# A change to a kernel

A Trainium2 kernel in raw Bass. Each change is traced through the code before it is run; then its result is given, and at the end why.

## The kernel

This version passes the check below. Parts that the changes do not touch are left out, as marked.

~~~python
from contextlib import ExitStack
import numpy as np
import concourse.bass as bass
import concourse.mybir as mybir
F32 = mybir.dt.float32
I32 = mybir.dt.int32
U32 = mybir.dt.uint32
BF16 = mybir.dt.bfloat16
F16 = mybir.dt.float16
ALU = mybir.AluOpType
ACT = mybir.ActivationFunctionType
AXX = mybir.AxisListType.X
ENG = mybir.EngineType
N = 3125
D = 256
T = 25
PT = 125
# ... lines 18 to 27 left out
    def n(self, count):
        assert 0 < count <= self.total, (count, self.total)
        return self.sem, self.base + count * self.step
# ... lines 31 to 43 left out
    def n(self, k):
        return self.marks[k % len(self.marks)].n(k // len(self.marks) + 1)
# ... lines 46 to 55 left out
class Kit:
    def __init__(self, nc, ctx, a, out):
        self.nc, self.ctx, self.a, self.out = nc, ctx, a, out
        self.n_sems = 0
        self.spare = {"sig": [], "dma": [], "gather": []}
        self.open = []
        self.every = []
        self.bank = [ctx.enter_context(nc.psum_tensor(f"bank{i}", [128, 512], F32)) for i in range(8)]
        self.met = self.semaphore("met")
        self.own_v = Own(self.semaphore("own_v"))
# ... lines 66 to 71 left out
        self.ident = self.cst[:, 0:128]
# ... lines 73 to 110 left out
    def sb(self, name, shape, dt=F32):
        return self.ctx.enter_context(self.nc.sbuf_tensor(name, shape, dt))
    def dram(self, name, shape, dt=F32):
        return self.nc.dram_tensor(name, shape, dt, kind="Internal").ap()
    def semaphore(self, name):
        self.n_sems += 1
        return self.ctx.enter_context(self.nc.semaphore(f"{name}_{self.n_sems}"))
    def W(self, cols, dt=F32):
        o = self.w_at
        self.w_at += cols
        assert self.w_at <= self.w_size, self.w_at
        x = self.big[:, o:o + cols]
        return x if dt is F32 else x.bitcast(dt)
# ... lines 124 to 129 left out
    def mark(self, total, step=1, keep=False, kind="sig"):
        spare = self.spare[kind]
        phys = spare.pop(0) if spare and not keep else [self.semaphore(kind), 0]
        m = Mark(phys[0], phys[1], total, step)
        phys[1] += total * step
        if not keep:
            self.open.append((kind, phys))
        self.every.append(m)
        return m
    def dma(self, total=1, keep=False, kind="dma", parts=1):
        return self.mark(total, 16 * parts, keep, kind)
    def ring(self, slots, total, kind="dma", keep=False, parts=1):
        return Ring([self.dma((total - r + slots - 1) // slots, keep, kind, parts) for r in range(min(slots, total))])
# ... lines 143 to 147 left out
        at = self.loads[self.n_loads % len(self.loads)]
# ... lines 149 to 161 left out
        _, vals = self.nc.values_load_multi_w_load_instructions(
            ap, engines=(etype,), min_val=0, max_val=hi,
            skip_runtime_bounds_check_because="tile numbers are sums of comparisons, bounded by the shapes")
# ... lines 165 to 176 left out
    def __init__(self, K, etype, table, hi, length=EP):
        self.K, self.etype, self.table, self.hi, self.length = K, etype, table, hi, length
# ... lines 179 to 182 left out
def ln_tile(K, v, t, src, last=None):
# ... lines 184 to 187 left out
    def __init__(self, K, fresh=False):
        self.K = K
        self.var, self.root = (K.mark(1) if fresh else None), K.mark(1)
    def scalar(self, a):
        K = self.K
# ... lines 193 to 197 left out
        K = self.K
# ... lines 199 to 201 left out
def ln_apply(K, v, t, o, src=None):
# ... lines 203 to 206 left out
        self.K, self.n, self.C, self.TP, self.wt, self.slot, self.row = K, n, C, TP, wt, slot, row
# ... lines 208 to 218 left out
        K, n, C, own = self.K, self.n, self.C, self.K.own_v
# ... lines 220 to 234 left out
        K, n, C, TP, own, b = self.K, self.n, self.C, self.TP, self.K.own_v, self.K.bank[7]
# ... lines 236 to 299 left out
        K, n, b = self.K, self.n, self.K.bank[7]
# ... lines 301 to 303 left out
class Rank:
    def __init__(self, K, oh, sc, x, al):
        self.K, self.oh, self.sc, self.x = K, oh, sc, x
# ... lines 307 to 313 left out
        self.totals, self.sums = K.mark(1, keep=True), K.mark(1, keep=True)
        self.begun, self.turned, self.compared, self.counted = (K.mark(1, keep=True) for _ in range(4))
    def ohw(self, i):
        return self.oh[:, i * EC:(i + 1) * EC]
    def windows(self, v, key):
        own = self.K.own_v
        kf, wf, lf, t1, i1 = self.kf, self.wf, self.lf, self.t1, self.i1
        v.tensor_copy(kf, key).then_inc(*own.up)
# ... lines 322 to 387 left out
    def turn_starts(self, p):
        K = self.K
        p.wait_ge(*self.begun.n(1))
        p.transpose(K.bank[7][0:T, 128:128 + T], self.tbe[0:T, 0:T], K.ident[0:T, 0:T]).then_inc(*self.turned.up)
    def past_starts(self, v):
        K = self.K
# ... lines 394 to 398 left out
        K = self.K
# ... lines 400 to 404 left out
class Sort:
# ... lines 406 to 410 left out
    def __init__(self, K):
        self.K = K
        W, g = K.W, K.g
# ... lines 414 to 418 left out
        self.at = K.w_at
# ... lines 420 to 439 left out
        self.ini_d, self.preset = K.dma(), K.mark(1)
# ... lines 441 to 449 left out
        self.tab, self.got = K.ring(4, T, parts=2), K.dma()
# ... lines 451 to 458 left out
        self.before, self.after = first, [c for _, c in sorted(rest)]
# ... lines 460 to 468 left out
        K, a = self.K, self.K.a
# ... lines 470 to 481 left out
        K = self.K
# ... lines 483 to 495 left out
        K, own, r = self.K, self.K.own_v, self.rank
# ... lines 497 to 602 left out
    def tensor(self, p):
        K, r = self.K, self.rank
# ... lines 605 to 609 left out
        for i in range(T):
            p.wait_ge(*self.spread.n(i + 1))
            m = p.matmul(K.bank[5][:, 0:EC], K.ident, self.x[:, i * EC:(i + 1) * EC], start=(i == 0), stop=(i == T - 1))
# ... lines 613 to 619 left out
        for e in range(self.NP):
# ... lines 621 to 630 left out
            if e % 10 == 7 and e // 10 < T:
# ... lines 632 to 635 left out
                p.transpose(K.bank[2 + t % 2][:, 0:PT], self.xn[t % 2][0:PT, 0:128], K.ident[0:PT, 0:PT])
                p.transpose(K.bank[2 + t % 2][:, 128:128 + PT], self.xn[t % 2][0:PT, 128:256], K.ident[0:PT, 0:PT]).then_inc(*self.flipped.up)
# ... lines 638 to 645 left out
    def scalar(self, a):
        K, r = self.K, self.rank
# ... lines 648 to 662 left out
        for e in range(self.NP):
            c = self.NS + e
            if not self.fused(e):
# ... lines 666 to 668 left out
                for b, half in enumerate((self.lo, self.hi)):
                    ins = a.activation(self.pl[e % self.RP][b], self.here[self.turn_at(e) % self.RH], ACT.Copy, scale=half[:, c:c + 1])
# ... lines 671 to 675 left out
    def turn_rows(self, a, t):
        K = self.K
# ... lines 678 to 680 left out
        a.activation(pair(self.xT[t % 2], PT), pair(K.bank[2 + t % 2], PT), ACT.Copy).then_inc(*self.turned.up)
    def keep_rows(self, a, t):
        K = self.K
# ... lines 684 to 686 left out
        a.activation(self.acc[0:PT, t * D:(t + 1) * D], K.bank[4 + t % 2][0:PT, 0:D], ACT.Copy, scale=K.dis[0:PT, t:t + 1]).then_inc(*self.stored.up)
    def gpsimd(self, g):
        K = self.K
# ... lines 690 to 702 left out
class SourceSort:
    def __init__(self, K, sort):
        self.K, self.sort = K, sort
        self.rank = Rank(K, sort.oh, sort.sc, sort.x[:, T * D:T * D + 2 * EC], K.W)
        self.ini = K.W(EP, I32)
        self.ini_s, self.preset, self.rows = K.dma(keep=True), K.mark(1, keep=True), K.mark(1, keep=True)
# ... lines 709 to 711 left out
        K = self.K
# ... lines 713 to 716 left out
        K, own, r = self.K, self.K.own_v, self.rank
# ... lines 718 to 769 left out
class SourceMoves:
# ... lines 771 to 773 left out
        self.K, self.rank = K, rank
        W = K.g
# ... lines 776 to 783 left out
        K, own, r = self.K, self.K.own_v, self.rank
# ... lines 785 to 801 left out
    def scalar(self, a):
        for e in range(self.N):
# ... lines 804 to 806 left out
            for b in range(2):
                ins = a.activation(self.pl[e % self.RP][b], self.here[e % self.RH], ACT.Copy, scale=self.half[b][:, e:e + 1])
            ins.then_inc(*self.scaled.up)
    def tensor(self, p, k):
        K, e = self.K, k - self.FIRST
# ... lines 812 to 818 left out
        K, own = self.K, self.K.own_v
# ... lines 820 to 824 left out
class SourceScatter:
    def __init__(self, K, sort):
        self.K, self.sort = K, sort
        self.first = SourceMoves.N
        self.sent = K.ring(4, EC - self.first, "gather", keep=True)
        self.done = self.first
    def gpsimd(self, g, count):
        K = self.K
# ... lines 833 to 845 left out
class EdgeRows:
    NB = 10
    REST = 128 * EP
    def __init__(self, K, sort):
        self.K, self.sort = K, sort
# ... lines 851 to 855 left out
        self.indexed, self.cleared, self.last = K.mark(1, keep=True), K.mark(1), K.dma()
        self.blank = K.ring(4, T, "gather", keep=True)
        self.got = K.ring(self.NB, EC, keep=True)
        self.put = K.ring(self.NB, EC, "gather", keep=True)
        self.g_done = self.s_done = 0
    def vector(self, v):
        K, own, r = self.K, self.K.own_v, self.sort.rank
# ... lines 863 to 888 left out
        K = self.K
# ... lines 890 to 897 left out
        K = self.K
# ... lines 899 to 904 left out
        K = self.K
# ... lines 906 to 918 left out
class Project:
    def __init__(self, K, n_stores, fresh=False):
        self.K = K
# ... lines 922 to 930 left out
    def transpose(self, p, t):
        K = self.K
        p.wait_ge(*self.normed.n(t + 1))
        if t >= 2:
            p.wait_ge(*self.turned.n(t - 1))
        p.transpose(K.bank[t % 2][:, 0:PT], self.xn[t % 2][0:PT, 0:128], K.ident[0:PT, 0:PT])
        p.transpose(K.bank[t % 2][:, 128:128 + PT], self.xn[t % 2][0:PT, 128:256], K.ident[0:PT, 0:PT]).then_inc(*self.flipped.up)
    def turn(self, a, t):
# ... lines 939 to 941 left out
        a.activation(pair(self.xT[t % 2], PT), pair(self.K.bank[t % 2], PT), ACT.Copy).then_inc(*self.turned.up)
# ... lines 943 to 954 left out
    def __init__(self, K, acc, edge_rows=None, beside=None, out=None):
        self.K, self.acc, self.edge_rows, self.beside, self.out = K, acc, edge_rows, beside, out
# ... lines 957 to 965 left out
        K = self.K
# ... lines 967 to 979 left out
        K, acc = self.K, self.acc
        at = Offsets(K, ENG.DVE, K.wiD, 24 * 256)
# ... lines 982 to 1030 left out
        self.K, self.acc, self.t_b = K, acc, t_b
# ... lines 1032 to 1037 left out
        K = self.K
# ... lines 1039 to 1046 left out
        K = self.K
# ... lines 1048 to 1052 left out
        K = self.K
# ... lines 1054 to 1066 left out
class Moe:
    def __init__(self, K, layer, E, top, F, NT, key, router, rbias, ecols, shared=False, post=None, side=None):
        self.K, self.layer, self.E, self.top, self.F, self.NT, self.ecols, self.shared = K, layer, E, top, F, NT, ecols, shared
        self.key, self.router, self.rbias, self.post, self.side = key, router, rbias, post, side
        g = K.g
        self.hc, self.nch, self.w2off, self.C = min(128, F), (F + 127) // 128, 2 * F, T * top
        C = self.C
        K.w_at, K.g_at = 0, 0
        self.w2 = self.nch * D
        self.RW, self.LH, self.LS, self.RT = (6, 2, 4, 3) if self.nch == 1 else (3, 1, 3, 3)
        self.w2s = K.W(E * self.w2)
# ... lines 1078 to 1084 left out
        self.n_w = (E + self.step - 1) // self.step
        self.every = max(1, (T - 1) // self.n_w)
        self.rw, self.rb, self.b1, self.b2 = g(2 * E), g(E), g(E * self.nch), g(D)
# ... lines 1088 to 1091 left out
        self.weights = K.dma(self.n_w, keep=True)
# ... lines 1093 to 1097 left out
        self.mk, self.mk2 = g(T * E), g(max(E, 8))
# ... lines 1099 to 1102 left out
        self.lg = g(T * E)
# ... lines 1104 to 1118 left out
        self.group = Group(K, E, C, 64, self.wt, g, self.si[0:PT, :], self.ri[0:PT, :])
# ... lines 1120 to 1129 left out
        if top == 2:
            self.gap, self.ratio = K.mark(1), K.mark(1)
        K.close()
        K.g_at = kept[1]
        self.nh = (F + 511) // 512
        self.nb = min(4, self.nch)
        self.RX, self.RB, self.RY2 = 6, 4, 4
        self.HB = 4 // self.nh
        self.xg, self.xgT = [g(D) for _ in range(self.RX)], [g(256) for _ in range(self.RT)]
        self.hT = [K.W(self.nch * 128) for _ in range(self.RT)]
        self.bsel = [g(8) for _ in range(self.RB)]
        self.ysb = [g(D) for _ in range(self.RY2)]
        self.rows_in = K.ring(self.RX, NT, "gather")
        self.w_in = K.ring(self.RW, NT)
        self.e_flip, self.e_turn, self.e_bias = K.mark(NT), K.mark(NT), K.mark(NT)
        self.e_hid, self.e_act = ([K.mark(NT) for _ in range(self.nh)] for _ in range(2))
        self.e_y, self.e_yc = K.mark(NT), K.mark(NT)
        if self.narrow:
            self.cleared = K.mark(1)
        self.y_out = K.ring(self.RY2, NT)
        if layer == 2:
# ... lines 1151 to 1156 stand in the diff
        self.RY = 4 * top
# ... lines 1158 to 1164 stand in the diff
            self.c_var, self.c_root, self.c_shift = (K.mark(T // 5) for _ in range(3))
        if layer == 0:
            self.table = K.W(T * D)
            self.c_norm, self.c_out = K.mark(T), K.ring(4, T, parts=2)
        if layer == 2:
            self.c_norm = K.mark(T)
        K.close()
    def shared_sync(self, s):
        load(s, self.t_ws, self.ws, self.K.a["L0_ws"])
    def scores_sync(self, s):
        K, a, E = self.K, self.K.a, self.E
        load(s, self.t_rw, self.rw, a[self.router])
        load(s, self.t_rb, self.rb[0:PT, :], a[self.rbias])
        load(s, self.t_b1, self.b1[0:self.hc, :], a[self.key + "b1"])
        load(s, self.t_b2, self.b2[0:E, :], a[self.key + "b2"])
        for t in range(T):
            s.wait_ge(*self.normed.n(t + 1))
            store_rows(s, K.tabA[t * PT:(t + 1) * PT, :], self.xn[t % self.RN][0:PT, :], self.x_out.up(t))
        for t in range(T - self.RN, T):
            s.wait_ge(*self.x_out.n(t))
    def weights_sync(self, s, i):
        lo, hi = i * self.step, min((i + 1) * self.step, self.E)
        s.dma_start(self.w2s[:, lo * self.w2:hi * self.w2].rearrange("p (e c) -> p e c", c=self.w2),
                    self.K.a[self.key + "w"].rearrange("p (e c) -> p e c", c=self.ecols)[:, lo:hi, self.w2off:]).then_inc(*self.weights.up)
# ... lines 1189 to 1193 left out
        K = self.K
# ... lines 1195 to 1204 left out
        K, own = self.K, self.K.own_v
# ... lines 1206 to 1211 left out
    def logit_rows(self, v, lo, hi):
        K, E, n = self.K, self.E, hi - lo
        lg = self.lg[0:PT, lo * E:hi * E].rearrange("p (t e) -> p t e", e=E)
# ... lines 1215 to 1217 left out
        v.tensor_tensor(lg, K.bank[6 + (lo > 0)][0:PT, 0:n * E].rearrange("p (t e) -> p t e", e=E),
                        self.rb[0:PT, :].unsqueeze(1).broadcast_to([PT, n, E]), ALU.add).then_inc(*K.own_v.up)
    def best(self, v, lo, hi):
        for t in range(lo, hi):
            v.max(out=self.m8[0:PT, 8 * t:8 * t + 8], in_=self.lg[0:PT, t * self.E:(t + 1) * self.E]).then_inc(*self.K.own_v.up)
    def best_at(self, v, lo, hi):
        for t in range(lo, hi):
            v.max_index(out=self.i8[0:PT, 8 * t:8 * t + 8], in_max=self.m8[0:PT, 8 * t:8 * t + 8],
                        in_values=self.lg[0:PT, t * self.E:(t + 1) * self.E]).then_inc(*self.K.own_v.up)
    def scores_flip(self, p, t):
        K, b = self.K, self.K.bank[t % 4]
# ... lines 1229 to 1231 left out
        p.transpose(b[:, 0:PT], self.xn[t % self.RN][0:PT, 0:128], K.ident[0:PT, 0:PT])
        p.transpose(b[:, 128:128 + PT], self.xn[t % self.RN][0:PT, 128:256], K.ident[0:PT, 0:PT]).then_inc(*self.flipped.up)
    def scores_tensor(self, p):
        K, E = self.K, self.E
# ... lines 1236 to 1238 left out
        for t in range(T):
            p.wait_ge(*self.turned.n(t + 1))
            self.logit_product(p, t, K.bank[6 + t // self.HALF], t % self.HALF * E, pair(self.xT[t % (1 + self.ahead)], PT))
            if t + self.ahead < T:
                self.scores_flip(p, t + self.ahead)
    def logit_product(self, p, t, b, at, xT):
        E = self.E
        for c in range(2):
            m = p.matmul(b[0:PT, at:at + E], xT[:, c, :], self.rw[:, c * E:(c + 1) * E], start=(c == 0), stop=(c == 1))
        m.then_inc(*self.logits.up)
    def scores_scalar(self, a):
        K = self.K
        self.stats.scalar(a)
        n = 1 + self.ahead
        for i in range(T):
# ... lines 1254 to 1256 left out
            a.activation(pair(self.xT[i % n], PT), pair(K.bank[i % 4], PT), ACT.Copy).then_inc(*self.turned.up)
# ... lines 1258 to 1260 left out
    def group_vector(self, v):
        K, own, top = self.K, self.K.own_v, self.top
        self.chosen(v)
        if top == 2:
            self.top_gap(v)
        if top == 2:
# ... lines 1267 to 1272 left out
    def chosen(self, v):
        K, own = self.K, self.K.own_v
        i83 = self.i8[0:PT, :].rearrange("p (t c) -> p t c", c=8)
        v.tensor_copy(self.ch[0:PT, :].rearrange("p (t k) -> p t k", k=self.top), i83[:, :, 0:self.top]).then_inc(*own.up)
# ... lines 1277 to 1289 left out
    def token_ones(self, v, c):
        K, pf, kf = self.K, self.group.pf, self.group.kf
# ... lines 1292 to 1295 left out
        v.tensor_scalar(ohk[0:PT, 0:64], self.iota16[0:PT, 0:64], kf[0:PT, c:c + 1], float(c // self.top), ALU.is_equal, ALU.mult)
# ... lines 1297 to 1315 left out
    def group_scalar(self, a):
        if self.top == 2:
# ... lines 1318 to 1326 left out
    def fused_sync(self, s):
        K, a, E = self.K, self.K.a, self.E
# ... lines 1329 to 1332 left out
        load(s, self.t_b1, self.b1[0:self.hc, :], a[self.key + "b1"])
        load(s, self.t_b2, self.b2[0:E, :], a[self.key + "b2"])
        for t in range(T):
            s.wait_ge(*self.hid[0].n(t + 1))
            i = t // self.every
            if t % self.every == 1 and i < self.n_w:
                lo, hi = i * self.step, min((i + 1) * self.step, E)
                s.dma_start(self.w2s[:, lo * self.w2:hi * self.w2].rearrange("p (e c) -> p e c", c=self.w2),
                            a[self.key + "w"].rearrange("p (e c) -> p e c", c=self.ecols)[:, lo:hi, self.w2off:]).then_inc(*self.weights.up)
# ... lines 1342 to 1351 left out
        K, own = self.K, self.K.own_v
# ... lines 1353 to 1366 left out
        K, own = self.K, self.K.own_v
# ... lines 1368 to 1398 left out
    def router_slot(self, p, n):
        K, E = self.K, self.E
        if n < T:
            p.wait_ge(*self.turned.n(n + 1))
            self.logit_product(p, n, K.bank[6], n * E, pair(self.xT[n], PT))
        if n + 2 < T:
            self.fused_flip(p, n + 2)
    def fused_flip(self, p, r):
        K, b = self.K, self.K.bank[0]
# ... lines 1408 to 1410 left out
        p.transpose(b[:, 0:PT], self.xn[r % 4][0:PT, 0:128], K.ident[0:PT, 0:PT])
        p.transpose(b[:, 128:128 + PT], self.xn[r % 4][0:PT, 128:256], K.ident[0:PT, 0:PT]).then_inc(*self.flipped.up)
# ... lines 1413 to 1466 left out
    def fused_turn(self, a, r):
        if r < T:
            a.wait_ge(*self.flipped.n(r + 1))
            a.activation(pair(self.xT[r], PT), pair(self.K.bank[0], PT), ACT.Copy).then_inc(*self.turned.up)
# ... lines 1471 to 1479 left out
    def expert_gpsimd(self, g):
        K = self.K
        for k in range(self.NT):
            if k >= self.RX:
                g.wait_ge(*self.e_flip.n(k - self.RX + 1))
            if self.shared and k >= 4:
                g.wait_ge(*self.e_hid[1].n(k - 3))
            g.indirect_dma_start(out=self.xg[k % self.RX], out_offset=None, in_=K.tabA, in_offset=row_index(self.tix, k)).then_inc(*self.rows_in.up(k))
            if self.shared and k >= 2:
                self.side.edges.gpsimd(g, 2)
                if k >= 6:
                    g.wait_ge(*self.e_y.n(k - 5))
                self.side.edges.gpsimd(g, 1 + k % 2)
                self.side.source.gpsimd(g, 1)
            elif self.side and k >= 2:
                self.side.gpsimd(g, 1)
            if self.layer == 2 and k % 8 == 7 and 23 <= k < 63:
                self.moved_rows(g, k // 8 - 2)
    def expert_sync(self, s):
        if self.shared:
            for i in range(2, self.NT):
# ... lines 1501 to 1506 stand in the diff
                s.wait_ge(*self.e_yc.n(k + 1))
                self.expert_rows(s, k)
            for k in range(self.NT - self.RY2, self.NT):
                s.wait_ge(*self.y_out.n(k))
    def expert_rows(self, eng, k):
        eng.dma_start(self.K.ytabs[self.layer][k * 128:(k + 1) * 128, :], self.ysb[k % self.RY2]).then_inc(*self.y_out.up(k))
    def expert_vector(self, v):
# ... lines 1514 to 1519 stand in the diff
            for h in self.hT:
                ins = v.memset(h[hc:128, :], 0.0)
            ins.then_inc(*self.cleared.up)
        v.wait_ge(*self.t_b1)
        for i in range(NT + self.LS):
            if i < NT:
                off = at.at(i)
                if i >= self.RB:
                    v.wait_ge(*self.e_act[nh - 1].n(i - self.RB + 1))
                v.tensor_copy(self.bsel[i % self.RB][0:hc, 0:nch], self.b1[0:hc, bass.ds(off, nch)]).then_inc(*self.e_bias.up)
            if 2 <= i < T + 2:
                self.mask(v, i - 2)
            if i >= self.LS:
                k = i - self.LS
                if k >= self.RY2:
                    v.wait_ge(*self.y_out.n(k - self.RY2))
                v.wait_ge(*self.e_y.n(k + 1))
                v.tensor_copy(self.ysb[k % self.RY2], K.bank[6 + k % 2][:, 0:D]).then_inc(*self.e_yc.up)
    def mask(self, v, t):
        K, own, E = self.K, self.K.own_v, self.E
        m, m2 = self.mk[0:PT, t * E:(t + 1) * E], self.mk2[0:PT, 0:E]
        if self.top == 2:
            v.tensor_scalar(m, K.iota[0:PT, 0:E], self.ch[0:PT, 2 * t:2 * t + 1], self.wA[0:PT, t:t + 1], ALU.is_equal, ALU.mult)
            if t:
                v.wait_ge(*own.all)
            v.tensor_scalar(m2, K.iota[0:PT, 0:E], self.ch[0:PT, 2 * t + 1:2 * t + 2], self.wB[0:PT, t:t + 1],
# ... lines 1546 to 1548 left out
        else:
            v.tensor_scalar(m, K.iota[0:PT, 0:E], self.ch[0:PT, t:t + 1], None, ALU.is_equal)
    def hidden(self, k, hf):
        return self.K.bank[2 + self.nh * (k % self.HB) + hf]
    def expert_tensor(self, p):
        K, NT, nh, nch, F = self.K, self.NT, self.nh, self.nch, self.F
        at = Offsets(K, ENG.PE, self.wiB, (self.E - 1) * self.w2, 64)
# ... lines 1556 to 1558 left out
        for i in range(NT + self.LS):
            if i < NT:
# ... lines 1561 to 1563 left out
                p.transpose(K.bank[i % 2][:, 0:128], self.xg[i % self.RX][:, 0:128], K.ident)
                p.transpose(K.bank[i % 2][:, 128:256], self.xg[i % self.RX][:, 128:256], K.ident).then_inc(*self.e_flip.up)
# ... lines 1566 to 1591 left out
    def expert_weights(self, a, at, k):
        src = self.K.a[self.key + "w"][:, bass.ds(at.at(k), self.w1c)]
        a.dma_start(self.w1s[k % self.RW], src).then_inc(*self.w_in.up(k))
    def expert_scalar(self, a):
        K, NT, nh, hc = self.K, self.NT, self.nh, self.hc
        at = Offsets(K, ENG.Activation, self.wi1, (self.E - 1) * self.ecols, 64)
        for k in range(self.RW):
            self.expert_weights(a, at, k)
        for i in range(NT + self.LS + 1):
            if i < NT:
# ... lines 1602 to 1604 left out
                a.activation(pair(self.xgT[i % self.RT], 128), pair(K.bank[i % 2], 128), ACT.Copy).then_inc(*self.e_turn.up)
            if self.LH <= i < NT + self.LH:
# ... lines 1607 to 1610 left out
                for hf in range(nh):
                    a.wait_ge(*self.e_hid[hf].n(k + 1))
                    for j in range(self.nb):
                        f = 4 * hf + j
                        ins = a.activation(self.hT[k % self.RT][0:hc, f * 128:(f + 1) * 128], self.hidden(k, hf)[0:hc, j * 128:j * 128 + 128],
                                           ACT.Gelu if self.layer == 0 else ACT.Relu, bias=self.bsel[k % self.RB][0:hc, f:f + 1])
# ... lines 1617 to 1619 left out
            if self.layer == 2 and i % 2 == 0 and 4 <= i < 2 * T + 4:
# ... lines 1621 to 1628 left out
    def combine_gpsimd(self, g):
        K = self.K
        for c in range(self.C):
            if c >= self.RY:
                g.wait_ge(*self.c_row.n(c - self.RY + 1))
            g.indirect_dma_start(out=self.yr[c % self.RY], out_offset=None, in_=K.ytabs[self.layer],
                                 in_offset=row_index(self.si, c)).then_inc(*self.y_in.up(c))
    def moved_rows(self, g, q):
        K = self.K
# ... lines 1638 to 1640 left out
        g.wait_ge(*self.c_base.n(5 * q + 5))
        g.tensor_tensor(x5, x5, self.bet[0:PT, :].unsqueeze(1).broadcast_to([PT, 5, D]), ALU.add).then_inc(*self.c_moved.up)
    def combine_vector(self, v):
        K, own, top = self.K, self.K.own_v, self.top
        for i in range(2, T + 2):
            if i >= 2:
# ... lines 1647 to 1649 left out
                v.wait_ge(*self.c_bias.n(t + 1))
                v.wait_ge(*self.y_in.n(top * t))
                if top == 2:
                    v.scalar_tensor_tensor(out=tp, in0=self.yr[(2 * t) % self.RY][0:PT, :], scalar=self.wA[0:PT, t:t + 1], in1=bias,
                                           op0=ALU.mult, op1=ALU.add).then_inc(*self.c_row.up)
                    v.wait_ge(*self.c_row.n(2 * t + 1))
                    v.wait_ge(*self.y_in.n(2 * t + 1))
                    v.scalar_tensor_tensor(out=self.ycol[0:PT, t * D:(t + 1) * D] if self.layer == 2 else tp,
                                           in0=self.yr[(2 * t + 1) % self.RY][0:PT, :], scalar=self.wB[0:PT, t:t + 1], in1=tp,
                                           op0=ALU.mult, op1=ALU.add).then_inc(*self.c_row.up)
                else:
                    v.tensor_tensor(tp, self.yr[t % self.RY][0:PT, :], bias, ALU.add).then_inc(*self.c_row.up)
                v.wait_ge(*self.c_row.n(top * (t + 1)))
                self.post(K, v, self, t, tp)
                if self.layer in (0, 2) and t % 5 == 1 and t > 5:
                    self.five_rows(v, t // 5 - 1)
                if self.layer == 2 and t % 5 == 4 and t > 5:
                    self.gained_rows(v, t // 5 - 1)
        if self.layer in (0, 2):
            self.five_rows(v, T // 5 - 1)
        if self.layer == 2:
# ... lines 1671 to 1673 left out
        K, own = self.K, self.K.own_v
# ... lines 1675 to 1680 left out
    def normal_rows(self, a, q):
        K = self.K
        a.wait_ge(*self.c_shift.n(q + 1))
        for t in range(5 * q, 5 * q + 5):
            if self.layer == 0:
                o, x = self.table[0:PT, t * D:(t + 1) * D], K.xt(t)
            else:
                o = x = self.ycol[0:PT, t * D:(t + 1) * D]
            a.activation(o, x, ACT.Identity, scale=K.rs[0:PT, t:t + 1], bias=self.back[0:PT, t:t + 1]).then_inc(*self.c_norm.up)
    def gained_rows(self, v, q):
        K, own = self.K, self.K.own_v
        y = self.ycol[0:PT, 5 * q * D:(5 * q + 5) * D]
# ... lines 1693 to 1695 left out
            v.wait_ge(*self.t_g)
        v.wait_ge(*self.c_norm.n(5 * q + 5))
        v.tensor_tensor(y3, y3, self.gam[0:PT, :].unsqueeze(1).broadcast_to([PT, 5, D]), ALU.mult).then_inc(*own.up)
        v.wait_ge(*self.c_moved.n(q + 1))
        v.wait_ge(*own.all)
        v.tensor_tensor(x5, x5, y, ALU.add).then_inc(*own.up)
        v.wait_ge(*own.all)
        for t in range(5 * q, 5 * q + 5):
            v.bn_stats(K.st[0:PT, 6 * t:6 * t + 6], K.xt(t)).then_inc(*own.up)
        v.wait_ge(*own.all)
        for t in range(5 * q, 5 * q + 5):
            v.bn_aggr(K.mv[0:PT, 2 * t:2 * t + 2], K.st[0:PT, 6 * t:6 * t + 6]).then_inc(*own.up)
    def table_sync(self, s):
        K = self.K
        for t in range(T):
            s.wait_ge(*self.c_norm.n(t + 1))
            store_rows(s, K.tabA[t * PT:(t + 1) * PT, :], self.table[0:PT, t * D:(t + 1) * D], self.c_out.up(t))
        for t in range(T - 4, T):
            s.wait_ge(*self.c_out.n(t))
# ... lines 1715 to 1720 stand in the diff
                t = i - 1
# ... lines 1722 to 1747 stand in the diff
        K = self.K
        if t == 0:
            a.wait_ge(*self.c_first.n(1))
        a.activation(self.ycol[0:PT, t * D:(t + 1) * D], K.xt(t), ACT.Identity, scale=K.rs[0:PT, t:t + 1],
                     bias=self.shift[0:PT, t:t + 1]).then_inc(*self.c_base.up)
    def five_roots(self, a, q):
        K = self.K
        var = K.mv[0:PT, 10 * q:10 * q + 10].rearrange("p (t c) -> p t c", c=2)[:, :, 1]
        a.wait_ge(*self.c_var.n(q + 1))
        a.activation(K.sd[0:PT, 5 * q:5 * q + 5], var, ACT.Sqrt, bias=K.epsT[0:PT, 0:1]).then_inc(*self.c_root.up)
    def sync(self, s):
        if self.shared:
            self.fused_sync(s)
        else:
            self.scores_sync(s)
            self.K.meet(s, "s")
            if self.side:
                self.side.sync(s, 2)
        self.K.meet(s, "s")
        self.expert_sync(s)
        self.K.meet(s, "s")
        if self.layer == 0:
            self.table_sync(s)
        self.K.meet(s, "s")
    def gpsimd(self, g):
# ... lines 1773 to 1783 left out
        if self.layer == 0:
# ... lines 1785 to 1830 left out
def post_norm(K, v, moe, t, tp):
    o = moe.ycol[0:PT, t * D:(t + 1) * D]
# ... lines 1833 to 1845 left out
        K.w_at = K.g_at = 0
        self.acc, self.h1, self.h2 = K.W(T * D), K.W(4 * N), K.W(2 * N)
class L1Mlp:
    CHUNKS = [(i * 500, min(500, N - i * 500)) for i in range(7)]
    def __init__(self, K, tab, source):
        self.K, self.tab, self.source = K, tab, source
        g = K.g
        K.g_at = 0
# ... lines 1854 to 1886 left out
    def flip(self, p, t):
        K, acc = self.K, self.tab.acc
        if t >= 2:
            p.wait_ge(*self.turned.n(t - 1))
        p.transpose(K.bank[t % 2][:, 0:PT], acc[0:PT, t * D:t * D + 128], K.ident[0:PT, 0:PT])
        p.transpose(K.bank[t % 2][:, 128:128 + PT], acc[0:PT, t * D + 128:t * D + 256], K.ident[0:PT, 0:PT]).then_inc(*self.flipped.up)
    def turn(self, a, t):
        K = self.K
# ... lines 1895 to 1897 left out
        a.activation(pair(self.xT[t % 3], PT), pair(K.bank[t % 2], PT), ACT.Copy).then_inc(*self.turned.up)
    def tensor(self, p):
        K = self.K
# ... lines 1901 to 1927 left out
        for t in range(T):
# ... lines 1929 to 1932 left out
            for o in range(2):
                m = p.transpose(K.bank[t % 4][0:PT, o * 128:(o + 1) * 128], self.h2v[:, o, t * PT:(t + 1) * PT], K.ident)
            m.then_inc(*self.back.up)
    def scalar(self, a):
        K = self.K
# ... lines 1938 to 1964 left out
        K, own = self.K, self.K.own_v
# ... lines 1966 to 2054 left out
class L2Project(Project):
    RT, RS = 7, 8
    def __init__(self, K, source):
        self.source = source
        W, g = K.W, K.g
        K.w_at = K.g_at = 0
# ... lines 2061 to 2081 left out
        self.got, self.tabT, self.tabB = K.dma(), K.ring(self.RT, T, parts=2), K.ring(self.RS, T, parts=2)
# ... lines 2083 to 2092 left out
        at = t * 2 * DP + c * DL
# ... lines 2094 to 2101 left out
        K, a = self.K, self.K.a
# ... lines 2103 to 2120 left out
    def vector(self, v):
        K, own = self.K, self.K.own_v
        v.tensor_scalar(self.outside, K.ident, 1.0, BIG, ALU.subtract, ALU.mult)
        v.tensor_copy(self.identB, K.ident)
# ... lines 2125 to 2166 left out
    def scalar(self, a):
        self.stats.scalar(a)
        a.wait_ge(*self.cleared.n(1))
        for i in range(T + 7):
            if i < T:
                self.turn(a, i)
            if 2 <= i < T + 2:
# ... lines 2174 to 2178 left out
                for m in range(2):
                    a.activation(self.whole(t, m)[:, 0:D], self.K.bank[2 + 2 * m + t % 2][0:PT, 0:D], ACT.Copy).then_inc(*self.stored.up)
            for c, late in ((0, 4), (1, 6)):
                if late <= i < T + late:
                    t = i - late
                    for m in range(2):
# ... lines 2185 to 2192 left out
                        a.activation(self.third(t, m, c), self.rest(t, m) if c else self.whole(t, m), ACT.Copy).then_inc(*self.part[c].up)
# ... lines 2194 to 2212 left out
class LocRows:
    NB, P = 4, 104
    def __init__(self, K, al, pieces):
        self.K, self.pieces, self.n = K, pieces, len(pieces)
        self.row = al(self.NB * self.n * 64, BF16)
        self.flipped, self.turned, self.kept = K.mark(1), K.mark(self.NB), K.dma(self.n)
    def tensor(self, p):
        K = self.K
        for b in range(self.NB):
            for c, (loc, table) in enumerate(self.pieces):
                m = p.transpose(K.bank[4 + b][0:self.P, 128 * c:128 * c + 128], loc[:, self.P * b:self.P * (b + 1)], K.ident)
        m.then_inc(*self.flipped.up)
    def scalar(self, a):
        K, w = self.K, 128 * self.n
        a.wait_ge(*self.flipped.n(1))
        for b in range(self.NB):
            a.activation(self.row[0:self.P, w * b:w * (b + 1)], K.bank[4 + b][0:self.P, 0:w], ACT.Copy).then_inc(*self.turned.up)
# ... lines 2230 to 2238 left out
        self.K, self.table = K, table
# ... lines 2240 to 2260 left out
        self.K, self.table = K, table
# ... lines 2262 to 2273 left out
    def at(self, k, n=1):
# ... lines 2275 to 2279 left out
class L2Max:
    NZ, NF, RB, RD, LF, LR, LE = 4, 4, 16, 4, 2, 3, 4
    def __init__(self, K, proj):
        self.K, self.pr = K, proj
        g = K.g
        K.w_at, K.g_at = proj.w_end, 0
# ... lines 2286 to 2295 left out
        self.line, self.whole, self.spread, self.field, self.top, self.low = (K.mark(NG) for _ in range(6))
# ... lines 2297 to 2305 left out
        K = self.K
# ... lines 2307 to 2311 left out
    def highest(self, v, g):
        v.wait_ge(*self.field.n(g + 1))
        v.tensor_reduce(self.pr.TM[0:PT, 4 * g:4 * g + self.size(g)],
                        self.K.bank[self.NZ + g % self.NF][0:PT, 0:128 * self.size(g)].rearrange("p (t e) -> p t e", e=128), AXX, ALU.max).then_inc(*self.top.up)
    def lowered(self, v, g):
        at = slice(4 * g, 4 * g + self.size(g))
        v.wait_ge(*self.top.n(g + 1))
        v.tensor_scalar(self.pr.NM[0:PT, at], self.pr.TM[0:PT, at], -1.0, None, ALU.mult).then_inc(*self.low.up)
    def vector(self, v):
        K, pr, flip = self.K, self.pr, self.flip
# ... lines 2322 to 2348 left out
    def scalar(self, a):
        K, pr = self.K, self.pr
        self.locs.scalar(a)
        for g in range(NG + self.LE):
            if g < NG:
# ... lines 2354 to 2356 left out
                a.activation(self.lin[:, 4 * g:4 * g + n], self.rows(4 * g, n)[:, :, D], ACT.Copy).then_inc(*self.line.up)
# ... lines 2358 to 2368 left out
    def spread_terms(self, a, g):
        K, pr = self.K, self.pr
# ... lines 2371 to 2373 left out
        for i in range(self.size(g)):
            k = 4 * g + i
            ins = a.activation(self.dg[g % self.RD][:, 128 * i:128 * i + 128], K.ident, ACT.Copy, scale=pr.Ecol[:, k:k + 1])
        ins.then_inc(*self.spread.up)
    def lay(self, p, g):
        K, n = self.K, self.size(g) * 128
# ... lines 2380 to 2385 left out
    def tensor(self, p):
        K, pr, flip = self.K, self.pr, self.flip
        at = Offsets(K, ENG.PE, pr.wi2[0], 24 * D)
        self.locs.tensor(p)
        p.wait_ge(*self.locs.turned.all)
        for q in range(NP):
# ... lines 2392 to 2399 left out
            p.matmul(z[:, 0:n * D].rearrange("p (t d) -> p t d", d=D), K.ident, self.rows(k, n)[:, :, 0:D], start=True, stop=False)
# ... lines 2401 to 2407 left out
class L2Combine:
    NB, P, WR = 4, 104, D + 2
    def __init__(self, K, proj):
        self.K, self.pr = K, proj
        g = K.g
        K.w_at, K.g_at = proj.w_end, 0
# ... lines 2414 to 2426 left out
        self.out = K.dma(5, parts=2)
# ... lines 2428 to 2430 left out
        K = self.K
# ... lines 2432 to 2435 left out
        K, pr, own, w = self.K, self.pr, self.K.own_v, 128 * self.NB // 2
# ... lines 2437 to 2471 left out
    def scalar(self, a):
        K, pr, w = self.K, self.pr, 128 * self.NB // 2
        a.wait_ge(*self.picks.n(1))
        a.activation(self.pick[0:self.P, :], K.bank[0][0:self.P, 0:self.NB * 2 * T], ACT.Copy).then_inc(*K.own_a.up)
        a.wait_ge(*self.flipped.n(1))
        a.wait_ge(*K.own_a.all)
        a.activation(self.runT[0:self.P, w:2 * w], K.bank[7][0:self.P, 0:w], ACT.Copy).then_inc(*self.back_a.up)
        a.wait_ge(*self.most.n(1))
        a.activation(self.rows[0:PT, :, D], K.bank[2][0:PT, 0:T], ACT.Copy, scale=-1.0).then_inc(*K.own_a.up)
        a.activation(self.rows[0:PT, :, D + 1], K.bank[2][0:PT, 0:T], ACT.Copy).then_inc(*K.own_a.up)
# ... lines 2482 to 2484 left out
        a.activation(self.exT[0:self.P, w:2 * w], K.bank[0][0:self.P, 0:w], ACT.Copy).then_inc(*self.back_a2.up)
# ... lines 2486 to 2491 left out
    def tensor(self, p):
        K, P = self.K, self.P
        p.wait_ge(*self.marked.n(1))
        p.wait_ge(*self.turned.n(1))
        for b in range(self.NB):
            n, at = self.size(b), b * 2 * T
            p.transpose(K.bank[0][0:n, at:at + T], self.of[0:T, b * P:b * P + n], K.ident[0:T, 0:T])
            m = p.transpose(K.bank[0][0:n, at + T:at + 2 * T], self.last[0:T, b * P:b * P + n], K.ident[0:T, 0:T])
        m.then_inc(*self.picks.up)
        p.wait_ge(*self.ran.n(1))
        for b in range(self.NB):
            n = self.size(b)
            m = p.transpose(K.bank[(1, 7)[b // 2]][0:n, b % 2 * 128:b % 2 * 128 + PT], self.run[0:PT, b * P:b * P + n], K.ident[0:PT, 0:PT])
# ... lines 2505 to 2517 left out
        for b in range(self.NB):
            n = self.size(b)
            m = p.transpose(K.bank[(5, 0)[b // 2]][0:n, b % 2 * 128:b % 2 * 128 + PT], self.ex[0:PT, b * P:b * P + n], K.ident[0:PT, 0:PT])
# ... lines 2521 to 2528 left out
        K = self.K
# ... lines 2530 to 2535 left out
class L2Sum:
    RB, LS, RO = 12, 4, 5
    def __init__(self, K, proj):
        self.K, self.pr = K, proj
        g = K.g
        K.w_at, K.g_at = proj.w_end, 0
# ... lines 2542 to 2555 left out
        K = self.K
# ... lines 2557 to 2561 left out
        K, pr, LS, flip = self.K, self.pr, self.LS, self.flip
        at = Offsets(K, ENG.DVE, K.wiD, 24 * D)
# ... lines 2564 to 2592 left out
    def scalar(self, a):
        K = self.K
        for k in range(NTE):
# ... lines 2596 to 2602 left out
            a.activation(self.oh2[k % self.RO][:, 0:PT], self.oh[k % self.RO][:, 0:PT], ACT.Copy, scale=s[:, 2:3]).then_inc(*self.weighted.up)
    def tensor(self, p):
        K, pr, LS, flip = self.K, self.pr, self.LS, self.flip
        at = Offsets(K, ENG.PE, pr.wi2[1], 24 * 2 * DP)
# ... lines 2607 to 2620 left out
class L2Out:
    def __init__(self, K, proj):
        self.K, self.pr = K, proj
        K.w_at, K.g_at = proj.w_end, 0
# ... lines 2625 to 2635 left out
        K = self.K
# ... lines 2637 to 2640 left out
        K = self.K
# ... lines 2642 to 2654 left out
        K = self.K
# ... lines 2656 to 2658 left out
    def flip(self, p, t):
        K, acc = self.K, self.pr.acc
        if t >= 2:
            p.wait_ge(*self.turned.n(t - 1))
        p.transpose(K.bank[t % 2][:, 0:PT], acc[0:PT, t * D:t * D + 128], K.ident[0:PT, 0:PT])
        p.transpose(K.bank[t % 2][:, 128:128 + PT], acc[0:PT, t * D + 128:t * D + 256], K.ident[0:PT, 0:PT]).then_inc(*self.flipped.up)
    def tensor(self, p):
        K = self.K
# ... lines 2667 to 2678 left out
    def scalar(self, a):
        for t in range(T):
# ... lines 2681 to 2683 left out
            a.activation(pair(self.xT[t % 2], PT), pair(self.K.bank[t % 2], PT), ACT.Copy).then_inc(*self.turned.up)
AW = D + 4
WA = D + 8
class L3Project(Project):
    def __init__(self, K):
        W, g = K.W, K.g
        K.w_at = K.g_at = 0
# ... lines 2691 to 2709 left out
        K, a = self.K, self.K.a
# ... lines 2711 to 2718 left out
    def vector(self, v):
        K, own = self.K, self.K.own_v
# ... lines 2721 to 2728 left out
        v.tensor_copy(self.identB, K.ident)
        v.memset(self.M3, -4.0 * BIG)
        v.tensor_scalar(self.outside, K.ident, 1.0, BIG, ALU.subtract, ALU.mult)
# ... lines 2732 to 2738 left out
    def scalar(self, a):
        K = self.K
        self.stats.scalar(a)
        for i in range(T + 2):
            if i >= 2:
# ... lines 2744 to 2746 left out
                a.activation(self.ft[0:PT, t * WA:(t + 1) * WA], p, ACT.Copy).then_inc(*self.stored.up)
# ... lines 2748 to 2750 left out
        K = self.K
# ... lines 2752 to 2768 left out
class L3Max:
    RG, RD, BANKS, AHEAD, BUFS = 16, 12, 8, 12, 3
    def __init__(self, K, proj):
        self.K, self.pr = K, proj
        g = K.g
        K.w_at, K.g_at = proj.w_end, 0
# ... lines 2775 to 2781 left out
        self.spread, self.half, self.field, self.top, self.kept = (K.mark(NTE) for _ in range(5))
    def gpsimd(self, g):
        K = self.K
# ... lines 2785 to 2798 left out
        K = self.K
# ... lines 2800 to 2815 left out
    def vector(self, v):
        K, pr, L = self.K, self.pr, self.BANKS
        at = Offsets(K, ENG.DVE, pr.wi4, 24 * 4)
        self.flip(v, 0)
        for i in range(NTE + L + 1):
            if i < NTE:
# ... lines 2822 to 2826 left out
                v.tensor_tensor(self.diagonals(i, 2, 2).rearrange("p (h e) -> p h e", h=2), K.ident.unsqueeze(1).broadcast_to([128, 2, 128]),
                                self.gb[i % self.RG][:, D + 2:D + 4].unsqueeze(2).broadcast_to([128, 2, 128]), ALU.mult).then_inc(*self.half.up)
            if L <= i < NTE + L:
# ... lines 2830 to 2833 left out
                v.tensor_reduce(self.tm[k % 4][0:PT, 0:4], K.bank[k % L][0:PT, :].rearrange("p (h e) -> p h e", h=4), AXX, ALU.max).then_inc(*self.top.up)
            if i >= L + 1:
                k = i - L - 1
                best = pr.M3[0:PT, bass.ds(at.at(k), 4)]
                v.wait_ge(*self.top.n(k + 1))
# ... lines 2839 to 2841 left out
    def scalar(self, a):
        K, pr = self.K, self.pr
        for k in range(NTE):
# ... lines 2845 to 2848 left out
            for h in range(2):
                a.activation(self.diagonals(k, h, 1), K.ident, ACT.Copy, scale=gb[:, D + h:D + h + 1])
            a.activation(pr.A1[:, 4 * k:4 * k + 4], gb[:, D:AW], ACT.Copy).then_inc(*self.spread.up)
    def tensor(self, p):
        K, pr = self.K, self.pr
        for k in range(NTE):
# ... lines 2855 to 2857 left out
            if k >= self.BANKS:
                p.wait_ge(*self.top.n(k - self.BANKS + 1))
# ... lines 2860 to 2865 left out
        self.K, self.pr = K, proj
        K.w_at, K.g_at = proj.w_end, 0
# ... lines 2868 to 2884 left out
class L3Sum:
    GB, RO, RG, BUFS, LAG, SCORE, EXP = 8, 30, 28, 4, 24, 11, 19
    def __init__(self, K, proj):
        self.K, self.pr = K, proj
        g = K.g
        K.w_at, K.g_at = proj.w_end, 0
# ... lines 2891 to 2912 left out
        K = self.K
# ... lines 2914 to 2930 left out
        K, pr, own, GB = self.K, self.pr, self.K.own_v, self.GB
# ... lines 2932 to 2978 left out
    def scalar(self, a):
        K, pr, GB = self.K, self.pr, self.GB
        for i in range(NTE + self.LAG - 1):
            if i >= self.LAG - 1:
# ... lines 2983 to 2986 left out
                a.activation(self.gb[k % self.RG][:, D:AW], pr.EX[:, 4 * k:4 * k + 4], ACT.Copy).then_inc(*self.joined.up)
            if i < NTE:
# ... lines 2989 to 2991 left out
                a.activation(self.oh[i % self.RO][:, 0:PT], K.bank[i % 2][:, 0:PT], ACT.Copy).then_inc(*self.turned.up)
# ... lines 2993 to 3073 left out
class Slices:
    RX = 7
    def __init__(self, K):
# ... lines 3077 to 3089 left out
        keep = K.w_at
# ... lines 3091 to 3096 left out
        K.w_at, K.g_at = keep, 0
# ... lines 3098 to 3147 left out
    def tensor(self, p):
# ... lines 3149 to 3151 left out
        for i in range(T + 4):
# ... lines 3153 to 3168 left out
            if i < T:
# ... lines 3170 to 3173 left out
                p.transpose(b[:, 0:PT], self.xn[i % self.RX][0:PT, 0:128], K.ident[0:PT, 0:PT])
                p.transpose(b[:, 128:128 + PT], self.xn[i % self.RX][0:PT, 128:256], K.ident[0:PT, 0:PT]).then_inc(*self.flipped.up)
# ... lines 3176 to 3197 left out
        for h in range(8):
            m = p.transpose(K.bank[5][0:64, h * 64:(h + 1) * 64], self.at[0:64, h * 64:(h + 1) * 64], K.ident[0:64, 0:64])
# ... lines 3200 to 3211 left out
        for i in range(T + 1):
            if i < T:
# ... lines 3214 to 3216 left out
                for q in range(4):
                    m = p.transpose(b[:, q * 128:q * 128 + PT], self.sw[0:PT, i * 512 + q * 128:i * 512 + (q + 1) * 128], K.ident[0:PT, 0:PT])
# ... lines 3219 to 3227 left out
    def scalar(self, a):
        K = self.K
        self.stats.scalar(a)
        for i in range(T + 2):
# ... lines 3232 to 3235 left out
            if i < T:
# ... lines 3237 to 3239 left out
                a.activation(pair(self.xT[i % 2], PT), pair(K.bank[7 * (i % 2)], PT), ACT.Copy).then_inc(*self.turned.up)
        K.meet(a, "a")
        a.activation(self.sums[0], K.bank[4][:, :], ACT.Copy).then_inc(*self.kept_a.up)
# ... lines 3243 to 3245 left out
        for t in range(T):
# ... lines 3247 to 3249 left out
            a.activation(self.wT[t % 3].rearrange("p (j n) -> p j n", j=4)[:, :, 0:PT],
                         K.bank[t % 3][:, :].rearrange("p (j n) -> p j n", j=4)[:, :, 0:PT], ACT.Copy).then_inc(*self.w_turn.up)
# ... lines 3252 to 3344 left out
def build(nc, a, out):
    ctx = ExitStack()
    with ctx:
# ... lines 3348 to 3389 left out
        block = ctx.enter_context(nc.Block())
        @block.vector
# ... lines 3392 to 3425 left out
        @block.scalar
# ... lines 3427 to 3459 left out
        @block.tensor
# ... lines 3461 to 3492 left out
        @block.gpsimd
# ... lines 3494 to 3526 left out
        @block.sync
# ... lines 3528 to 3572 left out
def layouts(i):
# ... lines 3574 to 3602 left out
    vec = [col(f["L1_gnn_" + k]) for k in ("b1", "bn_gamma", "bn_beta", "b2", "ln_w", "ln_b", "gn_w", "gn_b", "gn_ms")]
# ... lines 3604 to 3640 left out
~~~

## The check

Each version is built for the chip and then run in the instruction-level simulator with its race detector on. The run must end, and the outputs must be finite and agree with the reference within bounds. A version can fail by a data race, a semaphore race, a deadlock, NaN or inf, wrong values, a read of memory that it has not written, or a refusal by the build. The simulator fills memory that was never written with NaN and refuses most reads of bytes that still belong to an earlier tile.

## Change 1, to the kernel above

~~~diff
--- before.py
+++ after.py
@@ -1151,6 +1151,7 @@
             self.ycol, self.shift = K.W(T * D), g(T)
             self.gam, self.bet = K.W(D), K.W(D)
             self.t_g, self.t_be = K.ticket(), K.ticket()
+            self.block, self.b_clear, self.b_in = K.W(8 * D), K.mark(1, keep=True), K.dma(8, keep=True)
             self.c_first, self.c_base, self.c_moved = K.mark(1, keep=True), K.mark(T, keep=True), K.mark(T // 5, keep=True)
         K.close()
         K.w_at, K.g_at = (0 if top == 2 else kept[0]), kept[1]
@@ -1158,7 +1159,8 @@
         self.yr = [g(D) for _ in range(self.RY)]
         self.mkT, self.tmp = [g(128) for _ in range(4)], [g(D) for _ in range(2)]
         self.y_in = K.ring(8, C, "gather")
-        self.c_flip, self.c_turn, self.c_bias = (K.mark(T) for _ in range(3))
+        n = 4 if layer == 2 else T
+        self.c_flip, self.c_turn, self.c_bias = K.mark(n), K.mark(n), K.mark(T)
         self.back = g(T)
         self.c_row = K.mark(C)
         if self.layer in (0, 2):
@@ -1501,6 +1503,9 @@
                 self.side.sync(s, 1)
         else:
             if self.layer == 2:
+                s.wait_ge(*self.b_clear.n(1))
+                for j in range(8):
+                    s.dma_start(self.block[j * self.E:(j + 1) * self.E, j * D:(j + 1) * D], self.K.a[self.key + "b2"]).then_inc(*self.b_in.up)
                 load(s, self.t_g, self.gam, self.K.a["L2f_gam"])
                 load(s, self.t_be, self.bet, self.K.a["L2f_bet"])
             for k in range(self.NT):
@@ -1514,6 +1519,7 @@
         K, NT, nh, hc, nch = self.K, self.NT, self.nh, self.hc, self.nch
         at = Offsets(K, ENG.DVE, self.wi2, (self.E - 1) * nch, 64)
         if self.layer == 2:
+            v.memset(self.block, 0.0).then_inc(*self.b_clear.up)
             v.scalar_tensor_tensor(out=self.shift[0:PT, :], in0=K.mv[0:PT, :].rearrange("p (t c) -> p t c", c=2)[:, :, 0], scalar=-1.0,
                                    in1=K.rs[0:PT, :], op0=ALU.mult, op1=ALU.mult).then_inc(*self.c_first.up)
         if self.narrow:
@@ -1715,6 +1721,9 @@
         self.side.edges.landed(s)
     def combine_tensor(self, p):
         K, E = self.K, self.E
+        if self.layer == 2:
+            self.eight_products(p)
+            return
         p.wait_ge(*self.t_b2)
         for i in range(T + 1):
             if i >= 1:
@@ -1722,26 +1731,48 @@
                 p.wait_ge(*self.c_turn.n(t + 1))
                 if t >= 4:
                     p.wait_ge(*self.c_row.n(self.top * (t - 3)))
-                if self.layer == 2:
-                    p.wait_ge(*self.c_base.n(t + 1))
-                    p.matmul(K.bank[2 + t % 4][0:PT, 0:D], K.ident[0:PT, 0:PT], self.ycol[0:PT, t * D:(t + 1) * D], start=True, stop=False)
-                p.matmul(K.bank[2 + t % 4][0:PT, 0:D], self.mkT[t % 4][0:E, 0:PT], self.b2[0:E, :], start=(self.layer != 2), stop=True).then_inc(*self.c_bias.up)
+                p.matmul(K.bank[2 + t % 4][0:PT, 0:D], self.mkT[t % 4][0:E, 0:PT], self.b2[0:E, :], start=True, stop=True).then_inc(*self.c_bias.up)
             if i < T:
                 if i >= 2:
                     p.wait_ge(*self.c_turn.n(i - 1))
                 p.transpose(K.bank[i % 2][0:E, 0:PT], self.mk[0:PT, i * E:(i + 1) * E], K.ident[0:PT, 0:PT]).then_inc(*self.c_flip.up)
+    def eight(self, t):
+        return (t // 8, t % 8) if t < T - 1 else (3, 7)
+    def eight_products(self, p):
+        K, E = self.K, self.E
+        for q in range(4):
+            at = min(8 * q, T - 8) * E
+            p.transpose(K.bank[q % 2][:, q // 2 * 128:q // 2 * 128 + PT], self.mk[0:PT, at:at + 128], K.ident[0:PT, 0:PT]).then_inc(*self.c_flip.up)
+        p.wait_ge(*self.b_in.all)
+        p.wait_ge(*self.c_base.all)
+        for t in range(T):
+            q, j = self.eight(t)
+            b = K.bank[2 + t % 4][0:PT, 0:D]
+            p.wait_ge(*self.c_turn.n(q + 1))
+            if t >= 4:
+                p.wait_ge(*self.c_row.n(self.top * (t - 3)))
+            p.matmul(b, K.ident[0:PT, 0:PT], self.ycol[0:PT, t * D:(t + 1) * D], start=True, stop=False)
+            p.matmul(b, self.mkT[q][:, 0:PT], self.block[:, j * D:(j + 1) * D], start=False, stop=True).then_inc(*self.c_bias.up)
     def combine_scalar(self, a):
         K, E = self.K, self.E
+        if self.layer == 2:
+            for q in range(4):
+                a.wait_ge(*self.c_flip.n(q + 1))
+                a.activation(self.mkT[q][:, 0:PT], K.bank[q % 2][:, q // 2 * 128:q // 2 * 128 + PT], ACT.Copy).then_inc(*self.c_turn.up)
+            for q in range(T // 5):
+                self.five_roots(a, q)
+                self.normal_rows(a, q)
+            return
         for t in range(T):
             a.wait_ge(*self.c_flip.n(t + 1))
             if t >= 4:
                 a.wait_ge(*self.c_bias.n(t - 3))
             a.activation(self.mkT[t % 4][0:E, 0:PT], K.bank[t % 2][0:E, 0:PT], ACT.Copy).then_inc(*self.c_turn.up)
-            if self.layer in (0, 2) and t % 5 == 1 and t > 5:
+            if self.layer == 0 and t % 5 == 1 and t > 5:
                 self.five_roots(a, t // 5 - 1)
-            if self.layer in (0, 2) and t % 5 == 3 and t > 5:
+            if self.layer == 0 and t % 5 == 3 and t > 5:
                 self.normal_rows(a, t // 5 - 1)
-        if self.layer in (0, 2):
+        if self.layer == 0:
             self.five_roots(a, T // 5 - 1)
             self.normal_rows(a, T // 5 - 1)
     def base_rows(self, a, t):
~~~

### Trace

**1. The diff, hunk by hunk.**
- Init, layer 2: adds `block` = `K.W(8 * D)` (2048 fp32 columns, 8 KiB per partition), `b_clear` (1), `b_in` (8 DMAs, step 16).
- Init, combine: for layer 2 `c_flip` and `c_turn` have total 4; `c_bias` keeps T = 25.
- `expert_sync`: waits `b_clear`, then sends 8 DMAs of `b2` to the diagonal of `block`.
- `expert_vector`: memsets `block`, increments `b_clear`.
- `combine_tensor`: layer 2 returns early through `eight_products`, before `p.wait_ge(*self.t_b2)`.
- New `eight` and `eight_products`: 4 transposes to banks 0 and 1, 25 pairs of matmuls to banks 2 to 5.
- `combine_scalar`: layer 2 does 4 copies to `mkT[q]`, then roots and rows for q = 0..4.

**2. Shapes.** Eight blocks of E rows and a slice of 128 fit E = 16. For q = 0..3, `at` = 0, 128, 256, 272; the last slice ends at 400 = T * E, inside `mk`. Row r of `mkT[q]` is expert r % 16 of tile at/16 + r//16. `eight(0)` = (0,0), `eight(13)` = (1,5), `eight(23)` = (2,7), `eight(24)` = (3,7), which is tile 17 + 7 = 24. `block` column slice j holds `b2` on rows 16j..16j+15 and zero elsewhere, so each product picks its own tile. Values are right.

**3. Is `block` complete before PE reads it?** Memset increments `b_clear`; SP waits for 1 before the 8 DMAs; PE waits `b_in.all` = 8 * 16 = 128. The Trainium skill page on DMA says only the full increment means that data has landed; waiting for all eight sums meets that. The zeros are ordered through the same chain. All 128 rows are defined, so no NaN enters.

**4. Does `block` survive to the combine?** `K.w_at` returns to 0 with top == 2, but the printed W allocation after it is `table`, only for layer 0; `yr`, `mkT` and `tmp` come from `g`. The layer 2 combine therefore lays no printed tile over `block`. Space: `w_size` is at least 6 * 3125 + 6400 = 25150 columns from the other user of W. Layer 2's F is not printed, so the exact sum cannot be formed; growth is 2048 columns and gives no ground for a refusal.

**5. Semaphore counts.** `c_flip`: 4 increments, ACT waits 1..4. `c_turn`: 4 increments, PE waits q+1 = 1,1,..,2,..,3,..,4. `c_bias`: 25 increments, matching the vector loop. Totals match the declarations, so later users of the same physical semaphores have right bases.

**6. Can it deadlock?** PE needs `b_in`, `c_base`, `c_turn` and, from t = 4, `c_row.n(2)` upwards. ACT copies the four transposes before any wait on `c_var`. ACT performs roots 0 before vector's first five rows are taken at t = 6, and then rows 0, which vector needs at t = 9. The order roots, rows for q = 0..4 is that of the removed code. SP's wait on `b_clear` is met by the vector memset, which has no new wait before it. No cycle.

**7. Banks 2 to 5.** At t = 4 bank 2 is rewritten after `c_row.n(2)`: both vector operations of tile 0 are done, including the one that reads `bias`. At t = 24, `c_row.n(42)` closes tile 20. The first matmul has start=True and the second start=False, in one bank with no other open group. `ycol` is read before `c_bias` lets the vector overwrite it. This holds.

**8. Banks 0 and 1: may PE write while ACT reads?** The removed loop had `if i >= 2: p.wait_ge(*self.c_turn.n(i - 1))` ahead of each transpose, so bank 0 was not written again until ACT had copied it. The new loop has no wait at all:
- q = 0: PE writes bank 0, columns 0..124, `c_flip` = 1.
- q = 1: PE writes bank 1, columns 0..124.
- q = 2: PE writes bank 0, columns 128..252.
- q = 3: PE writes bank 1, columns 128..252.

ACT passes `c_flip.n(1)` and reads bank 0, columns 0..124, with nothing ordering that read against q = 2. Likewise its read of bank 1 after `c_flip.n(2)` is unordered against q = 3. Bytes are disjoint, but the bank and all four quadrants are the same. The Trainium skill's PSUM page says that a TensorE write and a ScalarE read in one bank and quadrant at once raise a collision even at disjoint columns, and that the guard must go by bank, not by address. PE issues q = 1 and q = 2 straight after q = 0, so the overlap is also likely in time. This is a PSUM bank conflict.

**9. The other wait that left.** Layer 2 still issues `load(s, self.t_b2, self.b2[0:E, :], ...)` in `scores_sync`, yet the early return skips the only printed wait on `t_b2`. Is its landing ordered before the next owner of those `g` bytes (`K.g_at = 0` in `L3Project`)? Loads share semaphores through `self.loads[self.n_loads % len(self.loads)]`, and a later ticket may cover it; those lines are left out. This remains possible, of the same kind as step 8.

**10. Remaining operands.** The ACT copy takes PSUM to SBUF over 128 partitions by 125; matmul operands have K = 128 in SBUF; memset is fp32 in SBUF. `mkT[q]` is written once each, so the dropped `c_bias` wait on slot reuse has nothing to protect. `c_base.all` covers every `ycol` row.

**11. Weighing.** Arithmetic, counts and progress all close. What stays open is PE writing banks 0 and 1 for q = 2 and q = 3 beside ACT's reads for q = 0 and q = 1. It exists at the first trips of the combine and would be reported as an unordered PSUM access. It passes only if the detector judges by bytes and not by bank. The unwaited `t_b2` load points to the same letter. The forecast is a data race.

Verdict before the run: it fails with a data race (chance of passing: 32 in 100).

### Result

The version failed with a data race.

~~~text
PsumBankConflict: PSUM bank conflict (core 0): Activation READ(bank0) and the earlier PE WRITE(bank0) both use PSUM bank 0, partitions 0-31, and nothing orders them: the earlier instruction is PE instruction #10619 and engine Activation is only synchronized with PE instructions through #10617.
Prior Instruction I-96292 :  PE Matmult out=[dt.float32@bank0_set+128:[[512, 128], [1, 125]]] in=[dt.float32@cst_set:[[928, 125], [1, 125]], dt.float32@small_set+1544:[[6144, 125], [1, 128]]] start_tensor_calc=True stop_tensor_calc=True is_transpose=True tile_size=(128, 128) tile_position=(0, 0)  update:S[sig_32]++1
Current Instruction I-55534 : ACT Activation wait:S[sig_32]>=321 out=[dt.float32@small_set+3752:[[6144, 128], [1, 125]]] in=[dt.float32@bank0_set:[[512, 128], [1, 125]], 0, 1, 0] func=ActivationFunctionType.Copy  update:S[sig_33]++1
~~~

## Trying a fix

Step 8 found it: PE #10619 is transpose q = 2 at `bank0_set+128`; ACT's `sig_32` wait for 321 is `c_flip.n(1)`, reaching only #10617. PE needs `c_turn.n(q - 1)` before q = 2 and 3. Step 9's skipped `t_b2` wait also returns.

~~~diff
--- before.py
+++ after.py
@@ -1722,8 +1722,8 @@
     def combine_tensor(self, p):
         K, E = self.K, self.E
+        p.wait_ge(*self.t_b2)
         if self.layer == 2:
             self.eight_products(p)
             return
-        p.wait_ge(*self.t_b2)
         for i in range(T + 1):
             if i >= 1:
@@ -1743,4 +1743,6 @@
         for q in range(4):
             at = min(8 * q, T - 8) * E
+            if q >= 2:
+                p.wait_ge(*self.c_turn.n(q - 1))
             p.transpose(K.bank[q % 2][:, q // 2 * 128:q // 2 * 128 + PT], self.mk[0:PT, at:at + 128], K.ident[0:PT, 0:PT]).then_inc(*self.c_flip.up)
         p.wait_ge(*self.b_in.all)
~~~

`c_turn.n(1)` and `c_turn.n(2)` order ACT's reads of banks 0 and 1 before q = 2 and q = 3 write them. ACT needs only the first two flips for those copies, so no cycle forms, and no total or space changes. The `t_b2` wait stands where it stood before the change. The remaining risk is a fault in the later roots, rows or left-out lines that the first report hid; a pass is likely. Chance of passing: 86 in 100.

The patched version passed the check.

The run confirms that the patch cures the fault in the simulator; the patched version was not run on a chip. The `c_turn` waits give up the overlap of transpose q = 2 with the copy of q = 0, and of transpose q = 3 with the copies of q = 0 and q = 1. The restored `t_b2` wait was not tested alone, so its need is not proven. The `b2` load that it waits for now feeds no printed read in layer 2.

## Why change 1 failed

The rule that decides the case is in the Trainium skill's page on PSUM: order two engines by bank × quadrant, not by address. Before the change, the wait on `c_turn.n(i - 1)` under `if i >= 2` protected these banks. A chip would be harmed if the two overlap: that page says that colliding readers mostly get wrong data.

The trace in hindsight. The forecast was right, and step 8 decided it. The result settles the condition in step 11, since the detector judges by bank and not by bytes. The patched version's pass supports steps 3 to 7 on order, counts, space and progress, in the simulator only. Step 9's doubt about `t_b2` rests on left-out lines and stays open: the message does not concern it, and the patched version restores the wait together with the other mend. Step 4's sum was left open for unprinted sizes. Step 10 is false in a detail: K = 128 holds only for the product of `mkT[q]` with `block`; the identity matmul with `ycol` and the transposes contract over PT = 125 partitions. This does not touch the verdict.

To carry over. When a transpose loop drops the wait on its consumer and packs several results into one PSUM bank at different columns, check every later write against every earlier read by bank and quadrant; disjoint columns give no protection.
